# A change to a kernel

A Trainium2 kernel in raw Bass. Each change is traced through the code before it is run; then its result is given, and at the end why.

## The inputs

The reference program's inputs, by name, type and shape:

~~~text
L0_attn_a_hidden_states: float32 [4, 512, 128]
L0_attn_a_Wq: float32 [128, 128]
L0_attn_a_Wk: float32 [128, 128]
L0_attn_a_Wv: float32 [128, 128]
L0_attn_a_Wo: float32 [128, 128]
L0_attn_a_norm_w: float32 [16]
L0_attn_b_W_Q: float32 [128, 128]
L0_attn_b_W_K: float32 [128, 128]
L0_attn_b_W_V: float32 [128, 128]
L0_ffn_Wqkv: float32 [6, 128, 3072]
L0_ffn_q_scale: float32 [6, 64]
L0_ffn_k_scale: float32 [6, 64]
L0_ffn_Wo: float32 [6, 1024, 128]
L0_ffn_ln_g: float32 [6, 128]
L0_ffn_ln_b: float32 [6, 128]
L0_ffn_W1: float32 [6, 128, 682]
L0_ffn_b1: float32 [6, 682]
L0_ffn_W2: float32 [6, 341, 128]
L0_ffn_b2: float32 [6, 128]
~~~

## The kernel

This version passes the check below. Parts that the changes do not touch are left out, as marked.

~~~python
LOG = {}
import numpy as np
def build_hybrid(nc, x_in, tabs, wa, wb, wf, out):
    import math
    from contextlib import ExitStack
    import concourse.bass as bass
    from concourse import mybir
    F32, F32R, BF16 = mybir.dt.float32, mybir.dt.float32r, mybir.dt.bfloat16
    ALU, ACT, AX = mybir.AluOpType, mybir.ActivationFunctionType, mybir.AxisListType
    C = 128
    B, N = 4, 512
    TOK = B * N
    DEPTH, HEADS, DH, WIN = 6, 16, 64, 32
    HQ = 4
    QUADS = HEADS // HQ
    TILES = N // 128
    FF = 341
    FFC = [128, 128, FF - 256]
    EPS = 1e-5
    AH, AD = 8, 16
    LN2 = math.log(2.0)
    ctx = ExitStack()
    with ctx:
        def sb(name, shape, dt=F32, scope=ctx):
            return scope.enter_context(nc.sbuf_tensor(name, shape, dt))
        def sem(name, scope=ctx):
            return scope.enter_context(nc.semaphore(name))
        class Signal:
            def __init__(self, name, per=1, count=1, ahead=0):
                self.sem, self.per, self.count, self.ahead = sem(name), per, count, ahead
        class Steps:
            def __init__(self, eng, step, used=((1, 0),)):
                self.eng, self.step = eng, step
                self.known = {} if isinstance(step, int) else {(m, c): eng.snap(step * m + c) for m, c in used}
            def count(self, sig, at=0):
                key = (sig.count * sig.per, (at + 1 + sig.ahead - sig.count) * sig.per)
                if isinstance(self.step, int):
                    assert self.step * key[0] + key[1] > 0
                    return self.step * key[0] + key[1]
                if key not in self.known:
                    LOG.setdefault(str(self.eng.engine), set()).add(key)
                    self.known[key] = self.eng.snap(self.step * key[0] + key[1])
                return self.known[key]
        ps = ctx.enter_context(nc.psum_tensor("ps", [128, 8, 512], F32))
        xT = sb("xT", [C, TOK])
        zT = sb("zT", [C, TOK])
# ... lines 47 to 84 stand in the diff
                        now = Steps(sp, n + 1, ((1, 0), (16, 0), (32, 0)))
                        for j in range(2):
                            sp.dma_start(w_raw[:, j], wf["wqkv"][bass.ds(n * 2 + j, 1)].rearrange("l c n -> (l c) n")).then_inc(raw_in[j].sem, 16)
                        for j in range(2):
                            sp.wait_ge(lo_done[j].sem, now.count(lo_done[j]))
                            for part, w in enumerate((w_hi, w_lo)):
                                sp.dma_start(split_w[bass.ds(n * 2 + j, 1), part].rearrange("l c n -> (l c) n"), w[:, j].bitcast(F32)).then_inc(split_out[j].sem, 16)
# ... lines 92 to 94 left out
                def _(pool):
                    cleared = sem("a_cleared", scope)
                    nc.gpsimd.memset(zero[:, :], 0.0).then_inc(cleared, 1)
                    pool.wait_ge(cleared, 1)
                    with pool.Fori(0, DEPTH * QUADS // 2) as n:
                        now = Steps(pool, n + 1, ((1, 0), (16, 0), (32, 0)))
                        for j in range(2):
                            pool.wait_ge(raw_in[j].sem, now.count(raw_in[j]))
                            pool.wait_ge(split_out[j].sem, now.count(split_out[j], -1))
                            nc.gpsimd.tensor_tensor(w_hi[:, j], w_raw[:, j], zero[:, :].broadcast_to([C, 6 * 128]), ALU.add).then_inc(hi_done[j].sem, 1)
                            pool.wait_ge(hi_done[j].sem, now.count(hi_done[j]))
# ... lines 106 to 232 stand in the diff
        STEPS = DEPTH * B
        NJ = 3
        NO, SS, FB = (3, 4), (5, 6), 7
        def per_quad(name, per=1, ahead=0):
            return Signal(name, per, QUADS, ahead)
        ORDER = ([("qk", 0, i) for i in range(4)] + [("qk", 1, i) for i in range(4)] + [("v", 0, i) for i in range(TILES)]
                 + [("qk", 2, i) for i in range(4)] + [("v", 1, i) for i in range(TILES)] + [("qk", 3, i) for i in range(4)]
# ... lines 240 to 267 left out
        PE_USES = [(1, -1), (1, 0), (1, 2), *((2, c) for c in range(-2, 1)), (3, -5), (3, -4), (3, -3), (3, 0), *((4, c) for c in range(-4, 2)),
                   (64, -64), (64, -32), *((256, 64 * c) for c in range(-4, 1))]
        ACT_USES = [(1, -1), (32, 32), (2, -1), (2, 0), (3, -5), (3, -4), (3, -3), *((4, c) for c in range(-3, 2))]
        POOL_USES = [*((4, c) for c in range(-4, 1)), *((16, c) for c in range(-12, 1, 4))]
        DVE_USES = [(1, -1), (1, 1), (3, -5), (3, -4), (3, -3), *((4, c) for c in range(-4, 2)), *((8, c) for c in range(-6, 1, 2)),
                    *((256, 64 * c) for c in range(-4, 1))]
        def stage_ffn(phase):
            scope = ExitStack()
            with scope:
                def t(name, shape, dt=F32):
                    return sb(f"f{phase}_" + name, shape, dt, scope=scope)
# ... lines 279 to 283 left out
                mask, ones = t("mask", [128, 768], BF16), t("ones", [128, 128])
                identb = t("identb", [128, 128], BF16)
                xs, xh, x1 = t("xs", [C, N]), t("xh", [C, N], F32R), t("x1", [C, N])
                xl = xs[:, :].bitcast(F32R)
                sq, ab, rn, u = t("sq", [128, 4, N]), t("ab", [128, 2, 4, N]), t("rn", [128, 2, N]), t("u", [128, 4, N])
# ... lines 289 to 295 left out
                consts, zeroed = sem(f"f{phase}_consts", scope), sem(f"f{phase}_zeroed", scope)
                masked, xs_first = sem(f"f{phase}_masked", scope), sem(f"f{phase}_xs_first", scope)
                split_first = sem(f"f{phase}_split_first", scope)
# ... lines 299 to 305 left out
                def steps_of(eng, step):
                    step(FIRST, False, True)
                    with eng.Fori(FIRST + 1, FIRST + STEPS) as s:
                        step(s, True, True)
                    step(FIRST + STEPS, True, False)
# ... lines 311 to 337 left out
                    def step(s, prev, cur, new_layer=None):
                        now = Steps(sp, s + 1, SP_USES)
                        if new_layer is not None:
                            sp.wait_ge(qk_read[3].sem, now.count(qk_read[3], -1))
                            load_qkv(new_layer)
                        next_col = N if not prev else sp.snap((s + 1) % B * N)
                        for k in range(QUADS):
                            if k in (1, 2) and cur:
                                i = k - 1
                                for tile in range(TILES):
                                    sp.wait_ge(v_read[tile].sem, now.count(v_read[tile], i))
                                half = slice(512 * i, 512 * i + 512)
                                sp.dma_start(vs[WIN:128, :, half], v[0:128 - WIN, :, half]).then_inc(vs_dma.sem, 16)
                                sp.dma_start(vs[0:WIN, 1:TILES, half], v[128 - WIN:128, 0:TILES - 1, half]).then_inc(vs_dma.sem, 16)
                            if k == 3 and cur:
                                sp.wait_ge(x2.sem, now.count(x2, -3))
                                sp.wait_ge(qk_ready[3].sem, now.count(qk_ready[3], 3))
                                sp.dma_start(xs[0:64, :], zT[0:64, bass.ds(next_col, N)]).then_inc(xs_done.sem, 16)
                                sp.dma_start(xs[64:128, 1:N], zT[64:128, bass.ds(next_col, N - 1)]).then_inc(xs_done.sem, 16)
                            if k == 3 and new_layer is not None:
                                sp.wait_ge(wo_ready.sem, now.count(wo_ready, -1))
                                load_out(new_layer)
                            if cur:
                                sp.wait_ge(s_ready.sem, now.count(s_ready, k - 1))
                                sp.wait_ge(rope_k.sem, now.count(rope_k, k))
                                for h in range(HQ):
                                    rows = slice(32 * h, 32 * h + 32)
                                    sp.dma_start(kb[rows, :, h, PAD:], ab[rows, k % 2, 2:4, :]).then_inc(k_dma.sem, 16)
                            if cur if k else prev:
                                g = k - 1
                                sp.wait_ge(o_ready[1].sem, now.count(o_ready[1], g - 1))
                                sp.wait_ge(p_tr.sem, now.count(p_tr, g))
                                for w in range(4):
                                    rows = slice(32 * w, 32 * w + 32)
                                    sp.dma_start(tb[rows, w, :], pt[rows, :]).then_inc(t_dma.sem, 16)
                        if new_layer is not None:
                            sp.wait_ge(x2.sem, now.count(x2, -1))
                            load_ff(new_layer)
# ... lines 376 to 410 left out
                                nc.tensor.matmul(bank("qk", g, i), wh[:, g, i, :], xh[:, :], start=True, stop=False)
                                nc.tensor.matmul(bank("qk", g, i), wh[:, g, i, :], xl, start=False, stop=False)
                                nc.tensor.matmul(bank("qk", g, i), wl[:, g, i, :], xh[:, :], start=False, stop=True).then_inc(qk_ready[i].sem, 1)
# ... lines 414 to 508 left out
                            nc.tensor.matmul(f, mean_w[:, :], fs[:, :], start=True, stop=True).then_inc(F["mean"].sem, 1)
# ... lines 510 to 513 left out
                            pe.wait_ge(F["sq"].sem, now.count(F["sq"], -1))
                            nc.tensor.matmul(f, mean_w[:, :], fq[:, :], start=True, stop=True).then_inc(F["var"].sem, 1)
# ... lines 516 to 551 left out
                                nc.scalar.activation(sq[:, i, :], bank("qk", g, i), ACT.Square).then_inc(sq_done.sem, 1)
                                nc.scalar.activation(ab[:, g % 2, i, :], bank("qk", g, i), ACT.Identity, scale=pa[:, g, i:i + 1]).then_inc(qk_read[i].sem, 1)
# ... lines 554 to 588 left out
                            act.wait_ge(F["x1"].sem, now.count(F["x1"], -1))
                            nc.scalar.activation(fs[0:64, :], x1[0:64, :], ACT.Copy).then_inc(fs_done.sem, 1)
                            nc.scalar.activation(fs[64:128, 1:N], x1[64:128, 0:N - 1], ACT.Copy).then_inc(fs_done.sem, 1)
                            act.wait_ge(F["xc"].sem, now.count(F["xc"], -1))
                            nc.scalar.activation(fq[:, :], fc[:, :], ACT.Square).then_inc(F["sq"].sem, 1)
# ... lines 594 to 597 left out
                            act.wait_ge(F["var"].sem, now.count(F["var"], -1))
                            nc.scalar.activation(fq[:, :], ps[:, FB, :], ACT.Ln, bias=EPS).then_inc(F["lnv"].sem, 1)
                            act.wait_ge(F["lnv"].sem, now.count(F["lnv"], -1))
                            nc.scalar.activation(fq[:, :], fq[:, :], ACT.Exp, scale=-0.5).then_inc(F["rstd"].sem, 1)
                            act.wait_ge(F["xn"].sem, now.count(F["xn"], -1))
# ... lines 603 to 628 left out
                    def step(s, prev, cur):
                        now = Steps(pool, s + 1, POOL_USES)
                        for k in range(QUADS):
                            if cur:
                                pool.wait_ge(sq_done.sem, now.count(sq_done, 4 * k + 3))
                                nc.gpsimd.tensor_tensor(sq[:, 0:3:2, :], sq[:, 0:3:2, :], sq[:, 1:4:2, :], ALU.add).then_inc(sq_sum.sem, 1)
                                pool.wait_ge(r_done.sem, now.count(r_done, k))
                                pool.wait_ge(gain.sem, now.count(gain, k))
                                nc.gpsimd.tensor_tensor(ab[:, k % 2, 0:2, :], u[:, 0:2, :], rn[:, 0:1, :].broadcast_to([128, 2, N]), ALU.mult).then_inc(rope_q.sem, 1)
                            if cur if k else prev:
                                g = k - 1
                                pool.wait_ge(p_inv.sem, now.count(p_inv, g))
                                prow = p[:, :].rearrange("p (n k) -> p n k", k=64)
                                nc.gpsimd.tensor_tensor(prow, prow, rs[:, :].unsqueeze(2).broadcast_to([128, 16, 64]), ALU.mult).then_inc(p_norm.sem, 1)
# ... lines 643 to 654 left out
                                nc.vector.tensor_tensor(x1[:, :], zT[:, cols], f, ALU.add).then_inc(F["x1"].sem, 1)
# ... lines 656 to 666 left out
                                dve.wait_ge(F["mean"].sem, now.count(F["mean"], -1))
                                nc.vector.tensor_tensor(fc[:, :], fs[:, :], f, ALU.subtract).then_inc(F["xc"].sem, 1)
# ... lines 669 to 693 left out
                                dve.wait_ge(F["rstd"].sem, now.count(F["rstd"], -1))
                                nc.vector.tensor_tensor(fc[:, :], fc[:, :], fq[:, :], ALU.mult).then_inc(F["xn"].sem, 1)
# ... lines 696 to 721 left out
        def stage_b():
            scope = ExitStack()
            with scope:
                def t(name, shape):
                    return sb("b_" + name, shape, scope=scope)
# ... lines 727 to 752 left out
                        nc.tensor.matmul(ps[:, 0, :], mean_w[:, :], xb[:, :], start=True, stop=True).then_inc(S["mean"].sem, 1)
                        pe.wait_ge(S["sq"].sem, now.count(S["sq"]))
                        nc.tensor.matmul(ps[:, 1, :], mean_w[:, :], sq[:, :], start=True, stop=True).then_inc(S["var"].sem, 1)
                        pe.wait_ge(S["xn"].sem, now.count(S["xn"]))
# ... lines 757 to 760 left out
                        last.then_inc(S["proj"].sem, 1)
                        pe.wait_ge(S["qk"].sem, now.count(S["qk"]))
# ... lines 763 to 765 left out
                        pe.wait_ge(S["st"].sem, now.count(S["st"]))
# ... lines 767 to 772 left out
                        nc.tensor.matmul(ps[:, 0, :], mean_w[:, :], xb[:, :], start=True, stop=True).then_inc(S["mean2"].sem, 1)
                        pe.wait_ge(S["sq2"].sem, now.count(S["sq2"]))
                        nc.tensor.matmul(ps[:, 1, :], mean_w[:, :], sq[:, :], start=True, stop=True).then_inc(S["var2"].sem, 1)
# ... lines 776 to 779 left out
                        act.wait_ge(S["xc"].sem, now.count(S["xc"]))
                        nc.scalar.activation(sq[:, :], xc[:, :], ACT.Square).then_inc(S["sq"].sem, 1)
                        act.wait_ge(S["var"].sem, now.count(S["var"]))
                        nc.scalar.activation(sq[:, :], ps[:, 1, :], ACT.Ln, bias=EPS).then_inc(S["lnv"].sem, 1)
                        act.wait_ge(S["lnv"].sem, now.count(S["lnv"]))
                        nc.scalar.activation(sq[:, :], sq[:, :], ACT.Exp, scale=-0.5).then_inc(S["rstd"].sem, 1)
                        act.wait_ge(S["proj"].sem, now.count(S["proj"]))
                        nc.scalar.activation(v[:, :], ps[:, 6, :], ACT.Copy).then_inc(S["v_sb"].sem, 1)
                        act.wait_ge(S["xc2"].sem, now.count(S["xc2"]))
                        nc.scalar.activation(sq[:, :], xc[:, :], ACT.Square).then_inc(S["sq2"].sem, 1)
                        act.wait_ge(S["var2"].sem, now.count(S["var2"]))
                        nc.scalar.activation(sq[:, :], ps[:, 1, :], ACT.Ln, bias=EPS).then_inc(S["lnv2"].sem, 1)
                        act.wait_ge(S["lnv2"].sem, now.count(S["lnv2"]))
                        nc.scalar.activation(sq[:, :], sq[:, :], ACT.Exp, scale=-0.5).then_inc(S["rstd2"].sem, 1)
                @block.vector
                def _(dve):
# ... lines 796 to 799 left out
                    with dve.Fori(0, B) as b:
                        now = Steps(dve, b + 1, USES)
                        cols = bass.ts(b, N)
                        dve.wait_ge(S["z"].sem, now.count(S["z"], -1))
                        nc.vector.tensor_tensor(xb[:, :], xT[:, cols], zT[:, cols], ALU.add).then_inc(S["x"].sem, 1)
                        dve.wait_ge(S["mean"].sem, now.count(S["mean"]))
                        nc.vector.tensor_tensor(xc[:, :], xb[:, :], ps[:, 0, :], ALU.subtract).then_inc(S["xc"].sem, 1)
                        dve.wait_ge(S["rstd"].sem, now.count(S["rstd"]))
                        nc.vector.tensor_tensor(xn[:, :], xc[:, :], sq[:, :], ALU.mult).then_inc(S["xn"].sem, 1)
                        dve.wait_ge(S["proj"].sem, now.count(S["proj"]))
# ... lines 810 to 813 left out
                            nc.vector.tensor_tensor(qk[:, i, :], rope[:, 2 * i, :], rope[:, 2 * i + 1, :], ALU.add).then_inc(S["qk"].sem, 1)
                        dve.wait_ge(S["scores"].sem, now.count(S["scores"]))
                        for i in range(TILES):
                            nc.vector.tensor_tensor(st[:, i, 128 * i:N], ps[:, 2 + i, 128 * i:N], decay[:, 0:N - 128 * i], ALU.mult).then_inc(S["st"].sem, 1)
                        dve.wait_ge(S["ret"].sem, now.count(S["ret"]))
                        nc.vector.tensor_tensor(xb[:, :], xb[:, :], ps[:, 7, :], ALU.add).then_inc(S["x2"].sem, 1)
                        dve.wait_ge(S["mean2"].sem, now.count(S["mean2"]))
                        nc.vector.tensor_tensor(xc[:, :], xb[:, :], ps[:, 0, :], ALU.subtract).then_inc(S["xc2"].sem, 1)
                        nc.vector.tensor_copy(xT[:, cols], xb[:, :]).then_inc(S["xout"].sem, 1)
                        dve.wait_ge(S["rstd2"].sem, now.count(S["rstd2"]))
                        dve.wait_ge(S["xout"].sem, now.count(S["xout"]))
                        nc.vector.tensor_tensor(zT[:, cols], xc[:, :], sq[:, :], ALU.mult).then_inc(S["z"].sem, 1)
        def finish():
            summed, stored = sem("summed"), sem("stored")
            with nc.Block() as block:
                @block.vector
                def _(dve):
                    for b in range(B):
                        cols = slice(N * b, N * b + N)
                        nc.vector.tensor_tensor(xT[:, cols], xT[:, cols], zT[:, cols], ALU.add).then_inc(summed, 1)
                @block.sync
                def _(sp):
                    for b in range(B):
                        cols = slice(N * b, N * b + N)
                        sp.wait_ge(summed, b + 1)
                        sp.dma_start(out[:, cols], xT[:, cols]).then_inc(stored, 16)
                    sp.wait_ge(stored, 16 * B)
# ... lines 841 to 845 left out
def constants():
    f = np.float32
    C = 128
# ... lines 849 to 856 left out
    half = np.arange(0, dh, 2, dtype=f)
# ... lines 858 to 861 left out
    scale = base.astype(np.float64)[None, :] ** power.astype(np.float64)[:, None]
# ... lines 863 to 870 left out
    t["mask"] = np.concatenate([np.tile(first, (1, 4)), np.tile(later, (1, 8))], 1)
# ... lines 872 to 874 left out
    scale = np.repeat(vec.astype(np.float64)[:, None] ** (pos / f(512.0)).astype(np.float64)[None, :], 2, axis=0)
# ... lines 876 to 882 left out
def kernel(**inputs):
# ... lines 884 to 886 left out
    nc = _bacc.Bacc("TRN2", target_bir_lowering=False, num_devices=1)
    arrays = {}
    def give(name, a):
        a = np.ascontiguousarray(a)
        arrays[name] = a
        return nc.dram_tensor(name, a.shape, _mybir.dt.from_np(a.dtype), kind="ExternalInput").ap()
# ... lines 893 to 900 stand in the diff
    qk = w[:, :, 0:2].transpose(0, 1, 3, 2, 5, 4, 6).reshape(6, 128, 4, 4, 128)
    wf["wqkv"] = give("wqkv", np.concatenate([qk, w[:, :, 2].reshape(6, 128, 4, 2, 128)], 3).transpose(0, 2, 1, 3, 4).reshape(24, 128, 768))
    qs, ks = (np.tile(i["L0_ffn_" + n].reshape(6, 1, 2, 32), (1, 4, 1, 1)).transpose(0, 1, 3, 2).reshape(6, 128, 2) for n in ("q_scale", "k_scale"))
    wf["pa"] = give("pa", np.concatenate([qs, ks], 2))
    wf["wout"] = give("wout", i["L0_ffn_Wo"])
    wf["w1"], wf["w2"] = give("w1", i["L0_ffn_W1"]), give("w2", i["L0_ffn_W2"])
# ... lines 907 to 914 left out
~~~

## The check

Each version is built for the chip and then run in the instruction-level simulator with its race detector on. The run must end, and the outputs must be finite and agree with the reference within bounds. A version can fail by a data race, a semaphore race, a deadlock, NaN or inf, wrong values, a read of memory that it has not written, or a refusal by the build. The simulator fills memory that was never written with NaN and refuses most reads of bytes that still belong to an earlier tile. The race detector takes semaphore waits and drains, with what follows from them, as order. Queue order serves between TensorE's matmuls and transposes, except in the row-tile case below; on another engine it does not order a compute instruction's write after an earlier compute instruction's read, whatever the distance. It also counts as data races, when nothing orders them, two engines on one PSUM bank and 32-partition quadrant, reads included; two matmuls from different row tiles of one tiling mode into one bank and quadrant; and two Pool instructions in which different Q7 cores both read or both write the same 16 partitions, the cores being counted from each operand's start partition. A wait on an engine's compute instruction covers its earlier compute instructions. Most reads of SBUF or PSUM bytes last written under another tensor's name are refused, padding included.

## Change 1, to the kernel above

~~~diff
--- before.py
+++ after.py
@@ -47,38 +47,51 @@
         mean_w = sb("mean_w", [C, C])
         split_w = nc.dram_tensor("split_w", (DEPTH * QUADS, 2, C, 6 * 128), F32, kind="Internal").ap()
         loaded = sem("loaded")
-        n_loaded = [0]
+        loaded_rest = sem("loaded_rest")
         def stage_a():
             scope = ExitStack()
             with scope:
-                def t(name, shape):
-                    return sb("a_" + name, shape, scope=scope)
-                wq, wk, wv, wo = (t(n, [C, C]) for n in ("wq", "wk", "wv", "wo"))
+                def t(name, shape, dt=F32):
+                    return sb("a_" + name, shape, dt, scope)
+                wq, wk, wv_wk, wo = t("wq", [C, C]), t("wk", [C, C]), t("wv_wk", [C, 2 * C]), t("wo", [C, C])
                 headmask, blockmask = t("headmask", [C, AH]), t("blockmask", [C, C])
-                causal, nw, ident = t("causal", [128, 128]), t("nw", [128, AD]), t("ident", [128, 128])
+                causal, nw, ident = t("causal", [128, 128]), t("nw", [C, 1]), t("ident", [128, 128])
                 w_raw, zero = t("w_raw", [C, 2, 6 * 128]), t("zero", [C, 1])
-                w_hi, w_lo = (sb("a_" + n, [C, 2, 6 * 128], F32R, scope) for n in ("w_hi", "w_lo"))
-                xc, sq, rstd, xn = (t(n, [C, 128]) for n in ("xc", "sq", "rstd", "xn"))
-                prj, zc, carry, qz = t("prj", [128, 512]), t("zc", [C, 128]), t("carry", [C, 1]), t("qz", [C, 128])
-                kz, st, state, upd = t("kz", [C, AH, 128]), t("st", [128, AH, 128]), t("state", [C, C]), t("upd", [C, C])
-                den, o, osq, ss, oT = t("den", [128, AH]), t("o", [128, C]), t("osq", [128, C]), t("ss", [128, AH]), t("oT", [C, 128])
-                S = {n: Signal("a_" + n) for n in (
-                    "mean", "xc", "sq", "var", "lnv", "rstd", "xn", "prj", "prj_sb", "zc", "carry", "qz", "kz", "s",
-                    "st", "o", "den", "den1", "denmax", "rden", "upd", "state", "on", "osq", "ss", "lnr", "rr", "on2", "on3",
-                    "oT", "oT_sb", "y", "x", "mean2", "xc2", "sq2", "var2", "lnv2", "rstd2")}
-                S["z"] = Signal("a_z", ahead=1)
+                w_hi, w_lo = t("w_hi", [C, 2, 6 * 128], F32R), t("w_lo", [C, 2, 6 * 128], F32R)
+                xc, sq, xn = t("xc", [C, N]), t("sq", [C, N]), t("xn", [C, N])
+                qk, vk = t("qk", [C, 2, N]), t("vk", [128, TILES, 2 * C])
+                ksum, qz, qm = t("ksum", [C, N]), t("qz", [C, N]), t("qm", [C, TILES, AH, 128])
+                state, den = t("state", [C, TILES, C]), t("den", [128, TILES * AH])
+                st = t("st", [128, 2, AH, 128])
+                o, osq, ss, oT = t("o", [128, N]), t("osq", [128, N]), t("ss", [128, TILES * AH]), t("oT", [C, N])
+                xb, xc2, sq2 = t("xb", [C, N]), t("xc2", [C, N]), t("sq2", [C, N])
+                S = {n: Signal("a_" + n) for n in ("mean", "xc", "sq", "var", "lnv", "rstd", "xn", "proj", "ksum", "qz", "states", "den", "denmax",
+                                                   "rden", "on", "osq", "ss", "lnr", "rr", "on2", "oT", "oT_sb", "y", "x1", "mean2", "xc2", "sq2",
+                                                   "var2", "rstd2", "z")}
+                S.update({n: Signal("a_" + n, ahead=1) for n in ("state", "den1")}, lnv2=Signal("a_lnv2", ahead=2),
+                         qk_sb=Signal("a_qk_sb", 2), vk_sb=Signal("a_vk_sb", 2), qm=Signal("a_qm", TILES))
+                s_tile, st_tile, o_tile = (Signal("a_" + n, 1, TILES) for n in ("s_tile", "st_tile", "o_tile"))
                 raw_in, hi_done, lo_done = ([Signal(f"{n}{j}", per) for j in range(2)] for n, per in (("raw_in", 16), ("hi_done", 1), ("lo_done", 1)))
                 split_out = [Signal(f"split_out{j}", 32, ahead=1) for j in range(2)]
+                PE_USES = [(1, c) for c in range(-1, 1)] + [(2, -2), (2, 0), (4, -4)] + [(4, c) for c in range(-7, -3)]
+                ACT_USES = [(1, -1), (1, 0), (4, -4)]
+                DVE_USES = [(1, -1), (1, 0), (2, 0)] + [(4, c) for c in range(-7, -3)]
+                LOADS = 11
                 block = scope.enter_context(nc.Block())
+                def steps_of(eng, step):
+                    step(0, False, True)
+                    with eng.Fori(1, B) as s:
+                        step(s, True, True)
+                    step(B, True, False)
                 @block.sync
                 def _(sp):
-                    parts = [(xT[:, :], x_in), (mean_w[:, :], tabs["mean_w"]), (ident[:, :], tabs["ident"]),
-                             (wq[:, :], wa["wq"]), (wk[:, :], wa["wk"]), (wv[:, :], wa["wv"]), (wo[:, :], wa["wo"]),
-                             (headmask[:, :], tabs["headmask"]), (blockmask[:, :], tabs["blockmask"]),
-                             (causal[:, :], tabs["causal"]), (nw[:, :], wa["nw"])]
-                    sp.sem_inc(S["z"].sem, 1)
-                    for dst, src in parts:
+                    for sig in (S["state"], S["den1"], S["lnv2"]):
+                        sp.sem_inc(sig.sem, sig.ahead)
+                    for dst, src in ((xT[:, 0:N], x_in[:, 0:N]), (mean_w[:, :], tabs["mean_w"]), (wq[:, :], wa["wq"]), (wk[:, :], wa["wk"]),
+                                     (wv_wk[:, :], wa["wv_wk"]), (headmask[:, :], tabs["headmask"]), (blockmask[:, :], tabs["blockmask"]),
+                                     (causal[:, :], tabs["causal"]), (wo[:, :], wa["wo"]), (nw[:, :], wa["nw"]), (ident[:, :], tabs["ident"])):
                         sp.dma_start(dst, src).then_inc(loaded, 16)
+                    sp.dma_start(xT[:, N:], x_in[:, N:]).then_inc(loaded_rest, 16)
                     for j in range(2):
                         sp.sem_inc(split_out[j].sem, 32)
                     with sp.Fori(0, DEPTH * QUADS // 2) as n:
@@ -106,127 +119,189 @@
                             nc.gpsimd.tensor_tensor(w_lo[:, j], w_raw[:, j], w_hi[:, j].bitcast(F32), ALU.subtract).then_inc(lo_done[j].sem, 1)
                 @block.tensor
                 def _(pe):
-                    pe.wait_ge(loaded, 16 * 11)
-                    with pe.Fori(0, B) as b:
-                        with pe.Fori(0, TILES) as i:
-                            n = b * TILES + i
-                            now = Steps(pe, n + 1)
-                            cols = bass.ts(n, 128)
-                            nc.tensor.matmul(ps[:, 0, 0:128], mean_w[:, :], xT[:, cols], start=True, stop=True).then_inc(S["mean"].sem, 1)
+                    def step(s, prev, cur):
+                        now = Steps(pe, s + 1, PE_USES)
+                        def score(i):
+                            if i == 0:
+                                pe.wait_ge(S["lnv2"].sem, now.count(S["lnv2"], -2))
+                                pe.wait_ge(S["qk_sb"].sem, now.count(S["qk_sb"], -1))
+                                pe.wait_ge(S["qm"].sem, now.count(S["qm"], -1))
+                            else:
+                                pe.wait_ge(st_tile.sem, now.count(st_tile, i - 1 - TILES))
+                            for half in range(2):
+                                last = nc.tensor.matmul(ps[:, 5 + half, :], qk[:, 1, 128 * i:128 * i + 128], qm[:, i, 4 * half:4 * half + 4, :],
+                                                        start=True, stop=True)
+                            last.then_inc(s_tile.sem, 1)
+                        def weigh(i):
+                            if i == 0:
+                                pe.wait_ge(S["vk_sb"].sem, now.count(S["vk_sb"], -1))
+                                pe.wait_ge(S["state"].sem, now.count(S["state"], -1))
+                            pe.wait_ge(st_tile.sem, now.count(st_tile, i - TILES))
+                            nc.tensor.matmul(ps[:, 7, 128 * i:128 * i + 128], qk[:, 0, 128 * i:128 * i + 128], state[:, i, :],
+                                             start=True, stop=False, skip_group_check=True)
+                            for h in range(AH):
+                                last = nc.tensor.matmul(ps[:, 7, 128 * i + AD * h:128 * i + AD * h + AD], st[:, i % 2, h, :], vk[:, i, AD * h:AD * h + AD],
+                                                        start=False, stop=True, skip_group_check=True)
+                            last.then_inc(o_tile.sem, 1)
+                        if cur:
+                            if prev:
+                                pe.wait_ge(loaded_rest, 16)
+                            pe.wait_ge(S["state"].sem, now.count(S["state"], -1))
+                            pe.wait_ge(S["den1"].sem, now.count(S["den1"], -1))
+                            cols = bass.ts(s, N) if prev else slice(0, N)
+                            nc.tensor.matmul(ps[:, 0, :], mean_w[:, :], xT[:, cols], start=True, stop=True).then_inc(S["mean"].sem, 1)
+                        if prev:
+                            score(0)
+                            score(1)
+                        if cur:
                             pe.wait_ge(S["sq"].sem, now.count(S["sq"]))
-                            nc.tensor.matmul(ps[:, 1, 0:128], mean_w[:, :], sq[:, :], start=True, stop=True).then_inc(S["var"].sem, 1)
+                            nc.tensor.matmul(ps[:, 0, :], mean_w[:, :], sq[:, :], start=True, stop=True).then_inc(S["var"].sem, 1)
+                        if prev:
+                            weigh(0)
+                            score(2)
+                        if cur:
                             pe.wait_ge(S["xn"].sem, now.count(S["xn"]))
-                            nc.tensor.matmul(ps[:, 2, 0:128], wq[:, :], xn[:, :], start=True, stop=True)
-                            nc.tensor.matmul(ps[:, 2, 128:256], wk[:, :], xn[:, :], start=True, stop=True)
-                            nc.tensor.matmul(ps[:, 2, 256:384], xn[:, :], wv[:, :], start=True, stop=True)
-                            nc.tensor.matmul(ps[:, 2, 384:512], xn[:, :], wk[:, :], start=True, stop=True).then_inc(S["prj"].sem, 1)
-                            pe.wait_ge(S["prj_sb"].sem, now.count(S["prj_sb"]))
-                            pe.wait_ge(S["kz"].sem, now.count(S["kz"]))
-                            for h in range(AH):
-                                last = nc.tensor.matmul(ps[:, 3 + h // 4, 128 * (h % 4):128 * (h % 4) + 128], kz[:, h, :], prj[:, 0:128],
+                            for i, w in enumerate((wq, wk)):
+                                nc.tensor.matmul(ps[:, 1 + i, :], w[:, :], xn[:, :], start=True, stop=True)
+                            for i in range(TILES):
+                                last = nc.tensor.matmul(ps[:, 3 + i // 2, 256 * (i % 2):256 * (i % 2) + 256], xn[:, 128 * i:128 * i + 128], wv_wk[:, :],
                                                         start=True, stop=True)
-                            last.then_inc(S["s"].sem, 1)
+                            last.then_inc(S["proj"].sem, 1)
+                        if prev:
+                            weigh(1)
+                            score(3)
+                            weigh(2)
+                            weigh(3)
+                        if cur:
+                            pe.wait_ge(S["vk_sb"].sem, now.count(S["vk_sb"]))
+                            for i in range(1, TILES):
+                                for j in range(i):
+                                    last = nc.tensor.matmul(ps[:, 0, 128 * i:128 * i + 128], vk[:, j, C:], vk[:, j, 0:C], start=j == 0, stop=j == i - 1)
+                            last.then_inc(S["states"].sem, 1)
                             pe.wait_ge(S["qz"].sem, now.count(S["qz"]))
-                            nc.tensor.matmul(ps[:, 6, 0:128], prj[:, 384:512], prj[:, 256:384], start=True, stop=True)
-                            nc.tensor.matmul(ps[:, 6, 128:128 + AH], qz[:, :], headmask[:, :], start=True, stop=True).then_inc(S["den"].sem, 1)
-                            pe.wait_ge(S["st"].sem, now.count(S["st"]))
-                            nc.tensor.matmul(ps[:, 5, 0:128], prj[:, 0:128], state[:, :], start=True, stop=False, skip_group_check=True)
-                            for h in range(AH):
-                                last = nc.tensor.matmul(ps[:, 5, AD * h:AD * h + AD], st[:, h, :], prj[:, 256 + AD * h:256 + AD * h + AD],
-                                                        start=False, stop=True, skip_group_check=True)
-                            last.then_inc(S["o"].sem, 1)
-                            pe.wait_ge(S["on3"].sem, now.count(S["on3"]))
-                            nc.tensor.transpose(ps[:, 7, 0:128], o[:, :], ident[:, :]).then_inc(S["oT"].sem, 1)
-                            pe.wait_ge(S["oT_sb"].sem, now.count(S["oT_sb"]))
-                            nc.tensor.matmul(ps[:, 7, 128:256], wo[:, :], oT[:, :], start=True, stop=True).then_inc(S["y"].sem, 1)
-                            pe.wait_ge(S["x"].sem, now.count(S["x"]))
-                            nc.tensor.matmul(ps[:, 0, 0:128], mean_w[:, :], xT[:, cols], start=True, stop=True).then_inc(S["mean2"].sem, 1)
-                            pe.wait_ge(S["sq2"].sem, now.count(S["sq2"]))
-                            nc.tensor.matmul(ps[:, 1, 0:128], mean_w[:, :], sq[:, :], start=True, stop=True).then_inc(S["var2"].sem, 1)
+                            for i in range(TILES):
+                                last = nc.tensor.matmul(ps[:, 0, AH * i:AH * i + AH], qz[:, 128 * i:128 * i + 128], headmask[:, :], start=True, stop=True)
+                            last.then_inc(S["den"].sem, 1)
+                        if prev:
+                            pe.wait_ge(S["on2"].sem, now.count(S["on2"], -1))
+                            for i in range(TILES):
+                                last = nc.tensor.transpose(ps[:, 5, 128 * i:128 * i + 128], o[:, 128 * i:128 * i + 128], ident[:, :])
+                            last.then_inc(S["oT"].sem, 1)
+                            pe.wait_ge(S["oT_sb"].sem, now.count(S["oT_sb"], -1))
+                            nc.tensor.matmul(ps[:, 6, :], wo[:, :], oT[:, :], start=True, stop=True).then_inc(S["y"].sem, 1)
+                            pe.wait_ge(S["x1"].sem, now.count(S["x1"], -1))
+                            nc.tensor.matmul(ps[:, 5, :], mean_w[:, :], xb[:, :], start=True, stop=True).then_inc(S["mean2"].sem, 1)
+                            pe.wait_ge(S["sq2"].sem, now.count(S["sq2"], -1))
+                            nc.tensor.matmul(ps[:, 6, :], mean_w[:, :], sq2[:, :], start=True, stop=True).then_inc(S["var2"].sem, 1)
+                    pe.wait_ge(loaded, 16 * LOADS)
+                    steps_of(pe, step)
                 @block.scalar
                 def _(act):
+                    def step(s, prev, cur):
+                        now = Steps(act, s + 1, ACT_USES)
+                        if cur:
+                            act.wait_ge(S["xc"].sem, now.count(S["xc"]))
+                            nc.scalar.activation(sq[:, :], xc[:, :], ACT.Square).then_inc(S["sq"].sem, 1)
+                            act.wait_ge(S["var"].sem, now.count(S["var"]))
+                            nc.scalar.activation(sq[:, :], ps[:, 0, :], ACT.Ln, bias=EPS).then_inc(S["lnv"].sem, 1)
+                            act.wait_ge(S["lnv"].sem, now.count(S["lnv"]))
+                            nc.scalar.activation(sq[:, :], sq[:, :], ACT.Exp, scale=-0.5).then_inc(S["rstd"].sem, 1)
+                            act.wait_ge(S["proj"].sem, now.count(S["proj"]))
+                            if prev:
+                                act.wait_ge(o_tile.sem, now.count(o_tile, -1))
+                            for i in range(2):
+                                nc.scalar.activation(qk[:, i, :], ps[:, 1 + i, :], ACT.Copy).then_inc(S["qk_sb"].sem, 1)
+                            for i in range(2):
+                                nc.scalar.activation(vk[:, 2 * i:2 * i + 2, :], ps[:, 3 + i, :].rearrange("p (t n) -> p t n", t=2), ACT.Copy).then_inc(S["vk_sb"].sem, 1)
+                        if prev:
+                            act.wait_ge(S["on"].sem, now.count(S["on"], -1))
+                            nc.scalar.activation(osq[:, :], o[:, :], ACT.Square).then_inc(S["osq"].sem, 1)
+                            act.wait_ge(S["ss"].sem, now.count(S["ss"], -1))
+                            nc.scalar.activation(ss[:, :], ss[:, :], ACT.Ln, bias=EPS, scale=1.0 / AD).then_inc(S["lnr"].sem, 1)
+                            act.wait_ge(S["lnr"].sem, now.count(S["lnr"], -1))
+                            nc.scalar.activation(ss[:, :], ss[:, :], ACT.Exp, scale=-0.5).then_inc(S["rr"].sem, 1)
+                        if cur:
+                            act.wait_ge(S["den"].sem, now.count(S["den"]))
+                            nc.scalar.activation(den[:, :], ps[:, 0, 0:TILES * AH], ACT.Abs).then_inc(S["den1"].sem, 1)
+                        if prev:
+                            act.wait_ge(S["oT"].sem, now.count(S["oT"], -1))
+                            nc.scalar.activation(oT[:, :], ps[:, 5, :], ACT.Identity, scale=nw[:, 0:1]).then_inc(S["oT_sb"].sem, 1)
+                            act.wait_ge(S["xc2"].sem, now.count(S["xc2"], -1))
+                            nc.scalar.activation(sq2[:, :], xc2[:, :], ACT.Square).then_inc(S["sq2"].sem, 1)
+                            act.wait_ge(S["var2"].sem, now.count(S["var2"], -1))
+                            nc.scalar.activation(sq2[:, :], ps[:, 6, :], ACT.Ln, bias=EPS).then_inc(S["lnv2"].sem, 1)
+                            act.wait_ge(S["lnv2"].sem, now.count(S["lnv2"], -1))
+                            nc.scalar.activation(sq2[:, :], sq2[:, :], ACT.Exp, scale=-0.5).then_inc(S["rstd2"].sem, 1)
                     act.preload_act_table_set("natural_log_exp_and_others")
-                    with act.Fori(0, B * TILES) as n:
-                        now = Steps(act, n + 1)
-                        act.wait_ge(S["xc"].sem, now.count(S["xc"]))
-                        nc.scalar.activation(sq[:, :], xc[:, :], ACT.Square).then_inc(S["sq"].sem, 1)
-                        act.wait_ge(S["var"].sem, now.count(S["var"]))
-                        nc.scalar.activation(rstd[:, :], ps[:, 1, 0:128], ACT.Ln, bias=EPS).then_inc(S["lnv"].sem, 1)
-                        act.wait_ge(S["lnv"].sem, now.count(S["lnv"]))
-                        nc.scalar.activation(rstd[:, :], rstd[:, :], ACT.Exp, scale=-0.5).then_inc(S["rstd"].sem, 1)
-                        act.wait_ge(S["prj"].sem, now.count(S["prj"]))
-                        nc.scalar.activation(prj[:, :], ps[:, 2, :], ACT.Copy).then_inc(S["prj_sb"].sem, 1)
-                        act.wait_ge(S["den"].sem, now.count(S["den"]))
-                        nc.scalar.activation(den[:, :], ps[:, 6, 128:128 + AH], ACT.Abs).then_inc(S["den1"].sem, 1)
-                        act.wait_ge(S["on"].sem, now.count(S["on"]))
-                        nc.scalar.activation(osq[:, :], o[:, :], ACT.Square).then_inc(S["osq"].sem, 1)
-                        act.wait_ge(S["ss"].sem, now.count(S["ss"]))
-                        nc.scalar.activation(ss[:, :], ss[:, :], ACT.Ln, bias=EPS, scale=1.0 / AD).then_inc(S["lnr"].sem, 1)
-                        act.wait_ge(S["lnr"].sem, now.count(S["lnr"]))
-                        nc.scalar.activation(ss[:, :], ss[:, :], ACT.Exp, scale=-0.5).then_inc(S["rr"].sem, 1)
-                        act.wait_ge(S["oT"].sem, now.count(S["oT"]))
-                        nc.scalar.activation(oT[:, :], ps[:, 7, 0:128], ACT.Copy).then_inc(S["oT_sb"].sem, 1)
-                        act.wait_ge(S["xc2"].sem, now.count(S["xc2"]))
-                        nc.scalar.activation(sq[:, :], xc[:, :], ACT.Square).then_inc(S["sq2"].sem, 1)
-                        act.wait_ge(S["var2"].sem, now.count(S["var2"]))
-                        nc.scalar.activation(rstd[:, :], ps[:, 1, 0:128], ACT.Ln, bias=EPS).then_inc(S["lnv2"].sem, 1)
-                        act.wait_ge(S["lnv2"].sem, now.count(S["lnv2"]))
-                        nc.scalar.activation(rstd[:, :], rstd[:, :], ACT.Exp, scale=-0.5).then_inc(S["rstd2"].sem, 1)
+                    act.wait_ge(loaded, 16 * LOADS)
+                    steps_of(act, step)
                 @block.vector
                 def _(dve):
-                    dve.wait_ge(loaded, 16 * 11)
-                    reset = sem("a_reset", scope)
-                    with dve.Fori(0, B) as b:
-                        nc.vector.memset(carry[:, :], 0.0).then_inc(reset, 1)
-                        nc.vector.memset(state[:, :], 0.0).then_inc(reset, 1)
-                        resets = dve.snap((b + 1) * 2)
-                        with dve.Fori(0, TILES) as i:
-                            n = b * TILES + i
-                            now = Steps(dve, n + 1, ((1, 0), (1, 1)))
-                            dve.wait_ge(reset, resets)
-                            cols = bass.ts(n, 128)
-                            dve.wait_ge(S["z"].sem, now.count(S["z"], -1))
+                    heads = lambda a: a.rearrange("p (g d) -> p g d", d=AD)
+                    def step(s, prev, cur):
+                        now = Steps(dve, s + 1, DVE_USES)
+                        col = (bass.ts(s, N), bass.ts(s - 1, N)) if prev and cur else (slice(0, N), slice(TOK - N, TOK))
+                        def mask(i):
+                            dve.wait_ge(s_tile.sem, now.count(s_tile, i - TILES))
+                            if i >= 2:
+                                dve.wait_ge(o_tile.sem, now.count(o_tile, i - 2 - TILES))
+                            nc.vector.tensor_tensor(st[:, i % 2], ps[:, 5:7, :].rearrange("p a (h q) -> p (a h) q", q=128),
+                                                    causal[:, :].unsqueeze(1).broadcast_to([128, AH, 128]), ALU.mult).then_inc(st_tile.sem, 1)
+                        if cur:
                             dve.wait_ge(S["mean"].sem, now.count(S["mean"]))
-                            nc.vector.tensor_tensor(xc[:, :], xT[:, cols], ps[:, 0, 0:128], ALU.subtract).then_inc(S["xc"].sem, 1)
+                            nc.vector.tensor_tensor(xc[:, :], xT[:, col[0]], ps[:, 0, :], ALU.subtract).then_inc(S["xc"].sem, 1)
+                        if prev:
+                            mask(0)
+                            mask(1)
+                        if cur:
                             dve.wait_ge(S["rstd"].sem, now.count(S["rstd"]))
-                            nc.vector.tensor_tensor(xn[:, :], xc[:, :], rstd[:, :], ALU.mult).then_inc(S["xn"].sem, 1)
-                            dve.wait_ge(S["prj_sb"].sem, now.count(S["prj_sb"]))
-                            nc.vector.tensor_tensor_scan(zc[:, :], prj[:, 128:256], prj[:, 128:256], carry[:, :], ALU.add, ALU.bypass).then_inc(S["zc"].sem, 1)
-                            nc.vector.tensor_tensor(kz[:, :, :], prj[:, 128:256].unsqueeze(1).broadcast_to([C, AH, 128]),
-                                                    headmask[:, :].unsqueeze(2).broadcast_to([C, AH, 128]), ALU.mult).then_inc(S["kz"].sem, 1)
-                            dve.wait_ge(S["zc"].sem, now.count(S["zc"]))
-                            nc.vector.tensor_copy(carry[:, :], zc[:, 127:128]).then_inc(S["carry"].sem, 1)
-                            nc.vector.tensor_tensor(qz[:, :], prj[:, 0:128], zc[:, :], ALU.mult).then_inc(S["qz"].sem, 1)
-                            dve.wait_ge(S["s"].sem, now.count(S["s"]))
-                            nc.vector.tensor_tensor(st[:, :, :], ps[:, 3:5, :].rearrange("p a (h q) -> p (a h) q", q=128),
-                                                    causal[:, :].unsqueeze(1).broadcast_to([128, AH, 128]), ALU.mult).then_inc(S["st"].sem, 1)
+                            nc.vector.tensor_tensor(xn[:, :], xc[:, :], sq[:, :], ALU.mult).then_inc(S["xn"].sem, 1)
+                        if prev:
+                            mask(2)
+                            mask(3)
+                            dve.wait_ge(o_tile.sem, now.count(o_tile, -1))
+                            dve.wait_ge(S["rden"].sem, now.count(S["rden"], -1))
+                            nc.vector.tensor_tensor(heads(o[:, :]), heads(ps[:, 7, :]), den[:, :].unsqueeze(2).broadcast_to([128, TILES * AH, AD]),
+                                                    ALU.mult).then_inc(S["on"].sem, 1)
+                        if cur:
+                            dve.wait_ge(S["qk_sb"].sem, now.count(S["qk_sb"]))
+                            nc.vector.tensor_tensor_scan(ksum[:, :], qk[:, 1, :], qk[:, 1, :], 0.0, ALU.add, ALU.bypass).then_inc(S["ksum"].sem, 1)
+                            dve.wait_ge(S["ksum"].sem, now.count(S["ksum"]))
+                            nc.vector.tensor_tensor(qz[:, :], qk[:, 0, :], ksum[:, :], ALU.mult).then_inc(S["qz"].sem, 1)
+                        if prev:
+                            dve.wait_ge(S["osq"].sem, now.count(S["osq"], -1))
+                            nc.vector.tensor_reduce(ss[:, :], heads(osq[:, :]), AX.X, ALU.add).then_inc(S["ss"].sem, 1)
+                        if cur:
+                            for i in range(TILES):
+                                nc.vector.tensor_tensor(qm[:, i], qk[:, 0, 128 * i:128 * i + 128].unsqueeze(1).broadcast_to([C, AH, 128]),
+                                                        headmask[:, :].unsqueeze(2).broadcast_to([C, AH, 128]), ALU.mult).then_inc(S["qm"].sem, 1)
+                                if prev and i == 0:
+                                    dve.wait_ge(S["rr"].sem, now.count(S["rr"], -1))
+                                    nc.vector.tensor_tensor(heads(o[:, :]), heads(o[:, :]), ss[:, :].unsqueeze(2).broadcast_to([128, TILES * AH, AD]),
+                                                            ALU.mult).then_inc(S["on2"].sem, 1)
+                            dve.wait_ge(S["states"].sem, now.count(S["states"]))
+                            nc.vector.tensor_tensor(state[:, 1:, :], ps[:, 0, C:].rearrange("p (t n) -> p t n", t=TILES - 1),
+                                                    blockmask[:, :].unsqueeze(1).broadcast_to([C, TILES - 1, C]), ALU.mult).then_inc(S["state"].sem, 1)
                             dve.wait_ge(S["den1"].sem, now.count(S["den1"]))
                             nc.vector.tensor_scalar_max(den[:, :], den[:, :], 1.0).then_inc(S["denmax"].sem, 1)
-                            nc.vector.tensor_tensor(upd[:, :], ps[:, 6, 0:128], blockmask[:, :], ALU.mult).then_inc(S["upd"].sem, 1)
-                            dve.wait_ge(S["upd"].sem, now.count(S["upd"]))
-                            dve.wait_ge(S["o"].sem, now.count(S["o"]))
-                            nc.vector.tensor_tensor(state[:, :], state[:, :], upd[:, :], ALU.add).then_inc(S["state"].sem, 1)
                             dve.wait_ge(S["denmax"].sem, now.count(S["denmax"]))
                             nc.vector.reciprocal(den[:, :], den[:, :]).then_inc(S["rden"].sem, 1)
-                            dve.wait_ge(S["rden"].sem, now.count(S["rden"]))
-                            nc.vector.tensor_tensor(o[:, :].rearrange("p (h d) -> p h d", d=AD), ps[:, 5, 0:128].rearrange("p (h d) -> p h d", d=AD),
-                                                    den[:, :].unsqueeze(2).broadcast_to([128, AH, AD]), ALU.mult).then_inc(S["on"].sem, 1)
-                            dve.wait_ge(S["osq"].sem, now.count(S["osq"]))
-                            nc.vector.tensor_reduce(ss[:, :], osq[:, :].rearrange("p (h d) -> p h d", d=AD), AX.X, ALU.add).then_inc(S["ss"].sem, 1)
-                            dve.wait_ge(S["rr"].sem, now.count(S["rr"]))
-                            nc.vector.tensor_tensor(o[:, :].rearrange("p (h d) -> p h d", d=AD), o[:, :].rearrange("p (h d) -> p h d", d=AD),
-                                                    ss[:, :].unsqueeze(2).broadcast_to([128, AH, AD]), ALU.mult).then_inc(S["on2"].sem, 1)
-                            dve.wait_ge(S["on2"].sem, now.count(S["on2"]))
-                            nc.vector.tensor_tensor(o[:, :].rearrange("p (h d) -> p h d", d=AD), o[:, :].rearrange("p (h d) -> p h d", d=AD),
-                                                    nw[:, :].unsqueeze(1).broadcast_to([128, AH, AD]), ALU.mult).then_inc(S["on3"].sem, 1)
-                            dve.wait_ge(S["y"].sem, now.count(S["y"]))
-                            nc.vector.tensor_tensor(xT[:, cols], xT[:, cols], ps[:, 7, 128:256], ALU.add).then_inc(S["x"].sem, 1)
-                            dve.wait_ge(S["mean2"].sem, now.count(S["mean2"]))
-                            nc.vector.tensor_tensor(xc[:, :], xT[:, cols], ps[:, 0, 0:128], ALU.subtract).then_inc(S["xc2"].sem, 1)
-                            dve.wait_ge(S["rstd2"].sem, now.count(S["rstd2"]))
-                            dve.wait_ge(S["state"].sem, now.count(S["state"]))
-                            dve.wait_ge(S["carry"].sem, now.count(S["carry"]))
-                            nc.vector.tensor_tensor(zT[:, cols], xc[:, :], rstd[:, :], ALU.mult).then_inc(S["z"].sem, 1)
+                        elif prev:
+                            dve.wait_ge(S["rr"].sem, now.count(S["rr"], -1))
+                            nc.vector.tensor_tensor(heads(o[:, :]), heads(o[:, :]), ss[:, :].unsqueeze(2).broadcast_to([128, TILES * AH, AD]),
+                                                    ALU.mult).then_inc(S["on2"].sem, 1)
+                        if prev:
+                            dve.wait_ge(S["y"].sem, now.count(S["y"], -1))
+                            nc.vector.tensor_tensor(xb[:, :], xT[:, col[1]], ps[:, 6, :], ALU.add).then_inc(S["x1"].sem, 1)
+                            dve.wait_ge(S["mean2"].sem, now.count(S["mean2"], -1))
+                            nc.vector.tensor_tensor(xc2[:, :], xb[:, :], ps[:, 5, :], ALU.subtract).then_inc(S["xc2"].sem, 1)
+                            nc.vector.tensor_copy(xT[:, col[1]], xb[:, :])
+                            dve.wait_ge(S["rstd2"].sem, now.count(S["rstd2"], -1))
+                            nc.vector.tensor_tensor(zT[:, col[1]], xc2[:, :], sq2[:, :], ALU.mult).then_inc(S["z"].sem, 1)
+                    nc.vector.memset(state[:, 0, :], 0.0)
+                    dve.wait_ge(loaded, 16 * LOADS)
+                    dve.wait_ge(loaded_rest, 16)
+                    steps_of(dve, step)
         PAD = WIN
         NORM_FLOOR_INV = 1e12
         PRE = 24
@@ -893,8 +968,9 @@
     i = {k: np.asarray(v) for k, v in inputs.items()}
     x = give("x", i["L0_attn_a_hidden_states"].reshape(-1, 128).T)
     tabs = {k: give("t_" + k, v) for k, v in constants().items()}
-    wa = {"wq": give("wq", i["L0_attn_a_Wq"].T), "wk": give("wk", i["L0_attn_a_Wk"].T), "wv": give("wv", i["L0_attn_a_Wv"].T),
-          "wo": give("wo", i["L0_attn_a_Wo"].T), "nw": give("nw", np.tile(i["L0_attn_a_norm_w"][None, :], (128, 1)))}
+    wqT, wkT, wvT = (i["L0_attn_a_" + n].T for n in ("Wq", "Wk", "Wv"))
+    wa = {"wq": give("wq", wqT), "wk": give("wk", wkT), "wv_wk": give("wv_wk", np.concatenate([wvT, wkT], 1)),
+          "wo": give("wo", i["L0_attn_a_Wo"].T), "nw": give("nw", np.tile(i["L0_attn_a_norm_w"], 8)[:, None])}
     wb = {n: give("ret_" + n, i["L0_attn_b_W_" + n[1].upper()]) for n in ("wq", "wk", "wv")}
     wf = {}
     w = i["L0_ffn_Wqkv"].reshape(6, 128, 3, 4, 4, 2, 32)
~~~

### Trace

1. The diff, hunk by hunk.
- `n_loaded` goes and `loaded_rest` comes.
- Stage A's tensors are renamed and widened from 128 to 512 columns (`xc`, `sq`, `xn`, `qk`, `vk`, `ksum`, `qz`, `qm`, `state`, `st`, `o`, `xb`, `xc2`, `sq2`).
- The signals are redefined: `state` and `den1` with ahead=1, `lnv2` with ahead=2, `qk_sb` and `vk_sb` per 2, `qm` per 4, and three per-tile signals of count 4.
- SP loads in a new order, with the rest of `xT` on its own semaphore.
- PE, ACT and DVE become software-pipelined over s = 0..4, with `prev` and `cur` halves.
- PSUM use: bank 0 holds mean, var, states and den; banks 1-2 hold q and k; banks 3-4 hold v|k; banks 5-6 hold scores, then oT, y, mean2 and var2; bank 7 holds o.
- The host packs `wv_wk` and makes `nw` a [128,1] column.

2. Loads. The tuple holds xT, mean_w, wq, wk, wv_wk, headmask, blockmask, causal, wo, nw and ident, which is 11, and `LOADS = 11`. PE, ACT and DVE all wait for 176. The `xT[:, N:]` load is waited for by DVE before its steps, and by PE at `if prev: pe.wait_ge(loaded_rest, 16)`. Host shapes: `wv_wk` is [128,256] and `nw` is 16 values tiled 8 times, [128,1]. Both match. Whether an unprinted line still names `n_loaded` cannot be seen; old stage A never advanced it, so nothing printed depends on it.

3. Space. `qm` takes 16384 bytes per partition, `st` 8192, the split buffers 18432, and the rest of stage A roughly 40 KiB. With `xT` and `zT` at 8192 each the printed sum stays near 100 KiB, far below about 208 KiB.

4. Count arithmetic. `count` gives step·count·per + (at+1+ahead−count)·per.
- `state` at −1: s=0 gives 1, met by `sp.sem_inc`; s=1 gives 2, so DVE's step-0 increment is needed.
- `den1` at 0: s=0 gives 2, the seed plus ACT's increment.
- `lnv2` at −2: s=1 gives 2 (seeds) and s=2 gives 3. At −1, s=1 gives 3.
- `s_tile` at i−4: s=1 gives 8+i−7 = i+1. `o_tile` at −1: s=1 gives 4.
- At s=4, step 5, `o_tile` at −1 gives 16, the total of four batches.

No assertion value is zero or below. Could seeds and real increments be confused? DVE's first `state` increment follows PE's wait at 1 through the mean, so no.

5. Does the pipeline stall? Run s=1. PE writes the mean, then score(0). score(1) needs mask(0), which DVE runs after `xc`, and `xc` needs only the mean. PE waits `sq` (ACT), writes var, then weigh(0), score(2), then waits `xn`. DVE's `xn` needs ACT's `rstd`, which needs var. mask(2) needs s_tile 2 and o_tile 0, both already issued. mask(3) needs o_tile 1 and score(3), which follow proj. ACT waits for all four o tiles before replacing `qk`, and weigh(3) needs only mask(3). Then `on`, `qk_sb`, `ksum`, `qz`, `osq`, `ss` and `rr` chain forward; PE's `on2` wait is met after DVE's first qm. No cycle appears. In s=0 and s=4 the absent halves remove both the waits and their producers.

6. SBUF reuse. Is `qk` overwritten while scores read it? ACT's `o_tile` wait at −1 covers PE's earlier reads. `qm`: DVE waits the same count before `on`. `state`: same wait. `st[:, i % 2]`: mask(2) and mask(3) wait o_tile of i−2; at the next batch mask(0) follows DVE's earlier o_tile wait for all four. `memset(state[:, 0, :])` has no increment, but weigh(0) waits for a later DVE instruction, and a wait covers earlier ones. These close.

7. The maths. Scores take lhsT=k and rhs=head-masked q, giving [key, head, query], as the old masked k did. States i=1..3 sum k_jᵀv_j over j<i, and tile 0 is zero. The scan over 512 columns starts at 0.0, which replaces the carry. The norm weight is applied as a partition scale after the transpose. The values agree with the old formulas.

8. PSUM banks 5 and 6. The transposes into bank 5 follow `on2`, which follows DVE's four mask reads. y into bank 6 is likewise after them. mean2 into bank 5 waits `x1`, and DVE's `y` and ACT's `oT_sb` precede it. var2 into bank 6 waits `sq2`, after DVE's `xb` read. The next score(0), which writes both banks, waits `lnv2`, ACT's bank-6 read, behind which DVE's bank-5 read lies. Closed.

9. PSUM bank 0, in order for s=0.
- PE writes the mean, DVE reads it for `xc`, ACT makes `sq`, PE writes var, ACT reads it for `lnv`.
- PE waits `vk_sb`, a later ACT instruction, so states (columns 128:512) may be written safely.
- PE then waits only `pe.wait_ge(S["qz"].sem, now.count(S["qz"]))` and writes `ps[:, 0, AH * i:AH * i + AH]`, columns 0:32 of the same bank.
- DVE, after `qz` and the four `qm` instructions, runs `dve.wait_ge(S["states"].sem, ...)` and reads `ps[:, 0, C:]` on all 128 partitions.

Does anything put the read before PE's den matmuls? `qz` is issued before that read on DVE, so the wait on it does not cover the read. Does anything put the den matmuls before the read? DVE's wait on `den1` stands after the `state` instruction, and `states` is incremented before den begins. For `prev` steps the extra `rr` wait lies before ACT's den wait. Neither direction is ordered.

10. Disjoint columns do not help: the Trainium skill's PSUM page says a different address in the same bank and quadrant still collides, between any two of the three engines. A second pair exists: ACT's `activation(den[:, :], ps[:, 0, 0:TILES * AH], ACT.Abs)` waits only `den`, and DVE's state read of bank 0 is unordered against it; reads against reads count too. In the old code the matching `upd` read of bank 6 stood after `dve.wait_ge(S["den1"].sem, ...)`, which ordered both pairs.

11. The next mean write into bank 0 waits both `state` and `den1`, so the clash stays inside one step; it recurs for s=0, 1, 2 and 3.

12. Weighing. Counts, progress, space and values hold on the printed lines. The one fault found is the unordered sharing of bank 0 by PE's den matmuls and DVE's state read, with ACT's Abs read as a second partner. It is present from the first batch and does not depend on a left-out line. The forecast is a data race reported on PSUM bank 0.

Verdict before the run: it fails with a data race (chance of passing: 5 in 100).

### Result

The version failed with a data race.

~~~text
PsumBankConflict: PSUM bank conflict (core 0): DVE READ(ps) and the earlier PE WRITE(ps) both use PSUM bank 0, partitions 0-31, and nothing orders them: the earlier instruction is PE instruction #18 and engine DVE is only synchronized with PE instructions through #14.
Prior Instruction I-169 :  PE Matmult out=[dt.float32@ps_set+24:[[4096, 128], [1, 8]]] in=[dt.float32@a_headmask_set:[[8, 128], [1, 8]], dt.float32@a_qz_set+384:[[512, 128], [1, 128]]] start_tensor_calc=True stop_tensor_calc=True tile_size=(128, 128) tile_position=(0, 0)  update:S[a_den]++1
Current Instruction I-450 : DVE TensorTensor wait:S[a_states]>=1 out=[dt.float32@a_state_set+128:[[512, 128], [1, 384]]] in=[dt.float32@ps_set+128:[[4096, 128], [1, 384]], dt.float32@a_blockmask_set:[[128, 128], [0, 3], [1, 128]]] op=AluOpType.mult  update:S[a_state]++1
~~~

## Trying a fix

Steps 9 and 10 found it: PE #18 is a den matmul, I-450 the DVE state read, both on bank 0. PE must await the current `state` increment before den, which also puts ACT's Abs after that read. A DVE-side `den1` wait would protect it too late.

~~~diff
--- before.py
+++ after.py
@@ -180,4 +180,5 @@
                             last.then_inc(S["states"].sem, 1)
                             pe.wait_ge(S["qz"].sem, now.count(S["qz"]))
+                            pe.wait_ge(S["state"].sem, now.count(S["state"]))
                             for i in range(TILES):
                                 last = nc.tensor.matmul(ps[:, 0, AH * i:AH * i + AH], qz[:, 128 * i:128 * i + 128], headmask[:, :], start=True, stop=True)
~~~

At s=0 the new wait asks for 2: the seed plus DVE's first increment. Den then follows the state read, and ACT's Abs follows den. DVE needs only `states`, and with `prev` also `osq` and `rr`, none of which needs this den, so no cycle forms. PE takes one more snapped count, (1, 1). The other banks and buffers close when traced; a fault hidden behind the first report remains the main risk. Chance of passing: 84 in 100.

The patched version passed the check.

The run confirms the added `state` wait; on a chip it was not run. It cures the fault, and PE can no longer run den while DVE makes `qm` or `on2`. The `qz` wait, now implied, could go. The try's "PE must await the current `state` increment" and "A DVE-side `den1` wait would protect it too late" claim too much: the `den1` wait is too late only at its present place, and moved before the `state` instruction it would order both pairs.

## Why change 1 failed

The columns are disjoint, but the deciding rule, from the check and the PSUM page, is per bank and quadrant. The page reports `PSUM_COLLISION` and mostly wrong read data when such accesses overlap on trn2, so a chip is exposed too; this kernel there: not run.

The trace in hindsight. Step 9 decided it: it tested both directions between the den matmuls and DVE's state read and found neither ordered, which is the reported pair. The second pair of step 10 was real by the code though the message does not name it; in the patched version the `Abs` read follows den, which follows the state read. The doubt about `n_loaded` in step 2 rested on left-out lines; the build reached simulation, so it is settled. Step 1 is false where it says that all the tensors it lists went from 128 to 512 columns: per partition `qk` and `vk` hold 1024 elements, `st` went from 1024 to 2048, and `qm` holds 4096.

To carry over. When a change moves two PSUM results into one bank, check for each pair of engines that their accesses to the same 32-partition quadrant of that bank, reads included, are ordered in one direction or the other, even where the columns are disjoint. The reader's wait on a semaphore incremented before the neighbour's write does not order that pair, nor does the writer's wait on one incremented by an instruction issued before the read.
